# A change to a kernel

A Trainium2 kernel in raw Bass. Each change is traced through the code before it is run; then its result is given, and at the end why.

## The inputs

From the reference program:

~~~python
kernel_name = 'mk_prb_d1_jaxref_r8_b76f73'
~~~

The reference program's inputs, by name, type and shape:

~~~text
L0_attn_u: float32 [4, 512, 128]
L0_attn_W_in: float32 [128, 812]
L0_attn_W_out: float32 [256, 128]
L0_attn_dt_bias: float32 [4]
L0_attn_B_bias: float32 [4, 128]
L0_attn_C_bias: float32 [4, 128]
L0_attn_B_norm_w: float32 [128]
L0_attn_C_norm_w: float32 [128]
L0_attn_D: float32 [4]
L0_ffn_Wr: float32 [128, 16]
L0_ffn_br: float32 [16]
L0_ffn_W1: float32 [16, 128, 512]
L0_ffn_W3: float32 [16, 128, 512]
L0_ffn_W2: float32 [16, 512, 128]
L0_ffn_gamma: float32 [16, 128]
L0_ffn_beta: float32 [16, 128]
~~~

## The kernel

This version passes the check below. Parts that the changes do not touch are left out, as marked.

~~~python
import concourse.bass as bass
from concourse import mybir
from contextlib import ExitStack
def build(nc, A_u, A_Win, A_Wout, A_dtb, A_Bb, A_Cb, A_Bw, A_Cw, A_D, A_Wr, A_br, A_W1, A_W3, A_W2,
          A_gamma, A_beta, A_out):
    fp32, bf16, fp16, i32 = mybir.dt.float32, mybir.dt.bfloat16, mybir.dt.float16, mybir.dt.int32
    ALU = mybir.AluOpType
    ACT = mybir.ActivationFunctionType
    X = mybir.AxisListType.X
    P = 128
    NBATCH, SEQ, DM = A_u.shape
    NT = NBATCH * SEQ // P
    TB = SEQ // P
    T = NT * P
    NH, DS = A_Bb.shape
    DI = A_Wout.shape[0]
    HD = DI // NH
    NA = (A_Win.shape[1] - 2 * DI - 2 * DS - 3 * NH)
    NE, _, F = A_W1.shape
    FC = F // P
    TOPK = 2
    NQ = TOPK * NT
    ZX, BC = 2 * DI, 2 * DS
    NARROW = 3 * NH + NA + NE
# ... lines 25 to 27 left out
    NFULL = TOPK * T // P
    NMIX = NE // 2
    assert HALVES - 2 * NFULL <= 2 * NMIX
    NB = NFULL + NMIX
    NU = NFULL + 2 * NMIX
    DUMP = 1 + TOPK * T
    NRES = DUMP + NB * P
    SETS = 4
    HALF = 3
    SLOTS = 2 * HALF
    FIVE, MIXED = 5, 2
    assert T <= 2048 and NA == 32
    assert NB == FIVE * NMIX and 2 * NB == FIVE * NT
    PRE = 8480
# ... lines 42 to 52 stand in the diff
    SUMMED = 8
    ROWS = ((8, 10), (10, 12), (12, 14), (14, 16))
    MAGIC = 1.5 * 2.0 ** 23
# ... lines 56 to 65 left out
    with ctx:
        def sb(name, shape, dt=fp32):
            return ctx.enter_context(nc.sbuf_tensor(name, shape, dt))
        def sem(name):
            return ctx.enter_context(nc.semaphore(name))
        def sems(name, n):
            return [sem(f"{name}{j}") for j in range(n)]
        bank = [ctx.enter_context(nc.psum_tensor(f"bank{i}", [P, 512], fp32)) for i in range(8)]
# ... lines 74 to 84 left out
        ident = sb("ident", [P, P])
# ... lines 86 to 137 left out
        pre = sb("pre", [P, PRE])
        used = [0]
        def scratch(shape, dt=fp32):
            n = 1
            for s in shape[1:]:
                n *= s
            flat = pre[:, :]
            words = n if dt not in (bf16, fp16) else (n + 1) // 2
            v = flat[:, used[0]:used[0] + words]
            used[0] += words
            if dt != fp32:
                v = v.bitcast(dt)
            if len(shape) == 3:
                v = v.rearrange("p (a b) -> p a b", b=shape[2])
            if len(shape) == 4:
                v = v.rearrange("p (a b c) -> p a b c", b=shape[2], c=shape[3])
            return v
# ... lines 155 to 175 left out
        nar = scratch([P, NT, NARROW])
        turns = scratch([P, NT, NH * NA])
# ... lines 178 to 193 left out
        dtp = scratch([P, NT, NH])
# ... lines 195 to 198 left out
        oh1 = scratch([P, NT, NE])
        oh2 = scratch([P, NT, NE])
        halves = scratch([P, NE])
        pairs = scratch([P, NE])
        left = scratch([P, NE])
        ends_l = scratch([P, NE])
        limit = scratch([P, NE])
        jump = scratch([P, NE])
        top = scratch([P, 1])
# ... lines 208 to 214 stand in the diff
        s_lane = scratch([P, TOPK, NT])
        v_neg = scratch([P, NB])
# ... lines 217 to 219 left out
        both_h = scratch([P, NT, NE], bf16)
# ... lines 221 to 226 left out
        x_in = sems("x_in", NBATCH)
        win_in, small_in, rest_in, xn_out, l_out = (sem(n) for n in (
            "win_in", "small_in", "rest_in", "xn_out", "l_out"))
        e_out = sem("e_out")
        l_in, e_in = sems("l_in", len(ROWS)), sems("e_in", 2)
        consts_set, later_set, pool_step, dve_step, act_step = (sem(n) for n in (
            "consts_set", "later_set", "pool_step", "dve_step", "act_step"))
        var_ready, rstd_ready, xnA_ready, xnV_ready, xnT_psum, xnT_ready, nar_psum, nar_ready = (sem(n) for n in (
            "var_ready", "rstd_ready", "xnA_ready", "xnV_ready", "xnT_psum", "xnT_ready", "nar_psum", "nar_ready"))
        spt_ready, spe_ready, spu_ready, spl_ready, spr_ready, bete_ready, bet1_ready = (sem(n) for n in (
            "spt_ready", "spe_ready", "spu_ready", "spl_ready", "spr_ready", "bete_ready", "bet1_ready"))
        adt_ready, L_psum, L_exp, L_copied, lrow_ready, erow_ready, bet_ready, betn_psum, omb_ready, turns_ready, theta_psum, theta_ready = (
            sem(n) for n in ("adt_ready", "L_psum", "L_exp", "L_copied", "lrow_ready", "erow_ready", "bet_ready", "betn_psum", "omb_ready",
                             "turns_ready", "theta_psum", "theta_ready"))
# ... lines 241 to 250 stand in the diff
        names = ("x_psum bc_psum sq_done ms_ready rms_ready k0_ready q0_ready ang_ready"
                 " trig_ready xd_ready rot_dve rot_pool k_rot kT_psum qT_psum kT_ready qT_ready"
                 " score_psum sd_ready x_ready xs_ready gate_ready qs_ready inter_psum intra_psum state_psum bcw_ready"
                 " state_dec state_ready y_ready out_psum acc_done")
        s = {n: sem(n) for n in names.split()}
        fnames = ("blkT_psum blkT_ready h1_psum h3_psum gl_ready hm_ready y_psum"
                  " st_ready mv_ready ve_ready rstd_ready yc_ready res_ready turned_psum turned")
        f = {n: sem("f_" + n) for n in fnames.split()}
# ... lines 259 to 266 stand in the diff
        def bc(ap, n, k):
            v = ap.unsqueeze(k + 1)
            shape = list(v.shape)
            shape[k + 1] = n
            return v.to_broadcast(shape)
# ... lines 272 to 294 left out
        def blocks_of(t):
            b0 = FIVE * (t // 2) + 2 * (t % 2)
# ... lines 297 to 300 left out
        def wait_xn(eng, t):
            b = t // TB
            if b in BY_ACT:
                eng.wait_ge(xnA_ready, BY_ACT.index(b) * TB + t % TB + 1)
            else:
                eng.wait_ge(xnV_ready, (b - len(BY_ACT)) * TB + t % TB + 1)
        @block.sync
        def _(sp_):
# ... lines 309 to 312 left out
            sp_.dma_start(w_in[:, WIDE:WIDE + NARROW - NE], A_Win[:, WIDE:]).then_inc(win_in, 16)
            sp_.dma_start(w_in[:, WIDE + NARROW - NE:], A_Wr).then_inc(win_in, 16)
            def spread(dst, src, done):
                sp_.dma_start(dst, src.rearrange("(o n) -> o n", o=1).to_broadcast([P, src.shape[0]]))\
                    .then_inc(done, 16)
            spread(br[:, :], A_br, small_in)
            spread(dtb[:, :], A_dtb, small_in)
            sp_.dma_start(w_in[:, 0:WIDE], A_Win[:, 0:WIDE]).then_inc(rest_in, 16)
# ... lines 321 to 325 left out
            sp_.dma_start(w_out[:, :, :], A_Wout.rearrange("(c p) d -> p c d", p=P)).then_inc(rest_in, 16)
            xn_v = xn_dram.rearrange("(t p) d -> p t d", p=P)
            for b in range(NBATCH):
                wait_xn(sp_, (b + 1) * TB - 1)
                sp_.dma_start(xn_v[:, b * TB:(b + 1) * TB, :], xrow[:, b * TB:(b + 1) * TB, :]).then_inc(xn_out, 16)
            def load(u):
# ... lines 332 to 334 left out
                if old >= 0:
                    sp_.wait_ge(f["h3_psum"], user(old) + 1)
# ... lines 337 to 341 left out
                for v, w in ((gam, A_gamma), (shift_y, A_beta)):
                    sp_.dma_start(v[lo:hi, b % SLOTS, :], w[bass.ds(e, 1), :].to_broadcast([hi - lo, DM]))\
                        .then_inc(gam_in[b % SLOTS], 16)
                if old >= 0:
                    sp_.wait_ge(f["y_psum"], user(old) + 1)
                sp_.dma_start(w2[:, slot, :, :], A_W2[bass.ds(e, 1)].rearrange("o (c p) d -> p (o c) d", p=P))\
                    .then_inc(w2_in[slot], 16)
            sp_.wait_ge(lrow_ready, 1)
            sp_.dma_start(l_dram.rearrange("t (h i) -> (t h) i", i=P), lrow[0:NT * NH, :]).then_inc(l_out, 16)
            sp_.wait_ge(erow_ready, 1)
            sp_.dma_start(e_dram.rearrange("t (h i) -> (t h) i", i=P), erow[0:NT * NH, :]).then_inc(e_out, 16)
            sp_.wait_ge(l_out, 16)
# ... lines 354 to 356 left out
            def load_row(t):
                again(sp_, s["qs_ready"], t - 1)
                sp_.dma_start(e_row[:, t % 2, :], e_dram[t:t + 1, :].to_broadcast([P, NH * P])).then_inc(e_in[t % 2], 16)
            sp_.wait_ge(e_out, 16)
            load_row(0)
            load_row(1)
            sp_.wait_ge(blk_e_ready, 1)
            for t in range(NT):
# ... lines 365 to 372 stand in the diff
                if q == 0:
                    for b in range(NB - SLOTS, NB):
                        sp_.wait_ge(res_out[b % SLOTS], 16 * nth(b, SLOTS))
                    sp_.wait_ge(s["sd_ready"], TOPK * T // (NH * P))
                p0, p1 = PARTS[q], PARTS[q + 1]
                for k in range(TOPK):
# ... lines 379 to 381 left out
                    sp_.dma_start(dst[:, p0:p1, :], rv[:, p0:p1, :]).then_inc(res_in[q], 16)
            out_v = A_out.rearrange("b (j p) d -> p (b j) d", p=P)
            for q in range(4):
                sp_.wait_ge(fin_ready, q + 1)
                sp_.dma_start(out_v[:, PARTS[q]:PARTS[q + 1], :], acc[:, PARTS[q]:PARTS[q + 1], :])\
                    .then_inc(out_done, 16)
            sp_.wait_ge(out_done, 64)
        @block.gpsimd
        def _(pool):
            g = nc.gpsimd
            n = [0]
            def link(ins):
                n[0] += 1
                ins.then_inc(pool_step, 1)
                pool.wait_ge(pool_step, n[0])
# ... lines 397 to 408 left out
            g.affine_select(out=neg_h[:, :, :], in_=neg_h[:, :, :], compare_op=ALU.is_gt, fill=NEG, base=0,
                            pattern=[[0, NH], [1, P]], channel_multiplier=-1).then_inc(consts_set, 1)
            for b in range(NBATCH):
                c = slice(b * TB, (b + 1) * TB)
# ... lines 413 to 415 left out
                    g.tensor_tensor(nmr[:, c], negm[:, c], rx[:, c], ALU.mult).then_inc(rstd_ready, 1)
                else:
# ... lines 418 to 424 stand in the diff
            link(g.iota(val[:, NT:], [[-P, NT]], base=-1, channel_multiplier=-1, allow_small_or_imprecise_dtypes=True))
            g.tensor_copy(val_h, val)
# ... lines 427 to 431 left out
            g.tensor_tensor(sp4[:, 0], nar[:, :, 0:NH], bc(dtb[:, :], NT, 0), ALU.add)
            g.tensor_copy(sp4[:, 1], nar[:, :, NH:2 * NH]).then_inc(spt_ready, 1)
# ... lines 434 to 449 left out
            g.tensor_scalar(dtp, dt_v, INV_2PI, None, ALU.mult).then_inc(dtp_ready, 1)
# ... lines 451 to 453 left out
            pool.wait_ge(omb_ready, 1)
# ... lines 455 to 461 left out
            g.tensor_tensor(lnw[:, :, :], lnG, L_s, ALU.subtract).then_inc(lnw_ready, 1)
            for z in (wstate[:, :, :], eL[:, 2]):
# ... lines 464 to 473 stand in the diff
                pool.wait_ge(l_in[q], 16)
                rows = decay[:, t, :].rearrange("p (h i) -> p h i", i=P)
                g.affine_select(out=rows, in_=rows, compare_op=ALU.is_gt, fill=NEG,
                                base=0, pattern=[[0, NH], [1, P]], channel_multiplier=-1).then_inc(rows_cut, 1)
            def square_own(t):
                again(pool, decay_done, t)
                g.affine_select(out=own_sq[:, :, :], in_=bc(own[:, t, :], P, 1), compare_op=ALU.is_equal, fill=0.0,
                                base=0, pattern=[[0, NH], [1, P]], channel_multiplier=-1).then_inc(own_ready, 1)
            def gather(b):
                if not exists(b):
                    return
                again(pool, f["blkT_psum"], b - SLOTS + 1)
                g.indirect_dma_start(out=blk[:, b % SLOTS, :], out_offset=None, in_=xn_dram,
                                     in_offset=bass.IndirectOffsetOnAxis(ap=gidx[:, entry(b):entry(b) + 1], axis=0))\
                    .then_inc(blk_in[b % SLOTS], 16)
# ... lines 489 to 491 left out
            pool.wait_ge(xn_out, 16 * NBATCH)
            pool.wait_ge(gidx_ready, 1)
# ... lines 494 to 497 left out
            def rot_sine(t):
# ... lines 499 to 502 left out
                sn = bc(trig[:, 0, :, :], 2, 0)
                x1, x2 = kq[:, :, :, 0:NA], kq[:, :, :, NA:2 * NA]
                g.tensor_tensor(rot[:, 1], x2, sn, ALU.mult).then_inc(s["rot_pool"], 1)
                g.tensor_tensor(rot[:, 3], x1, sn, ALU.mult).then_inc(s["rot_pool"], 1)
# ... lines 507 to 517 stand in the diff
                pool.wait_ge(e_in[t % 2], 16 * (t // 2 + 1))
# ... lines 519 to 526 left out
            def store(b):
# ... lines 528 to 530 left out
                g.indirect_dma_start(out=res_dram, in_=res[:, b % HALF, :], in_offset=None,
                                     out_offset=bass.IndirectOffsetOnAxis(ap=sidx[:, entry(b):entry(b) + 1], axis=0))\
                    .then_inc(res_out[b % SLOTS], 16)
            def iteration(t, first, second, blocks):
                b0, b1, b2 = blocks
# ... lines 536 to 559 left out
        def _(pe):
# ... lines 561 to 583 left out
            for q in range(2 * NBATCH):
# ... lines 585 to 588 left out
                m(bank[Z_BANKS[q]][:, :], w_in[:, c * P:(c + 1) * P], xnT[:, b * SEQ:(b + 1) * SEQ],
                  start=True, stop=True).then_inc(z_psum, 1)
# ... lines 591 to 595 left out
            last.then_inc(tot_psum, 1)
            pe.wait_ge(bet_ready, 1)
            pe.wait_ge(z_ready, 4)
# ... lines 599 to 602 left out
            m(o4[:, :, 0:TB - 1, :], wrap[:, :], b4[:, :, 1:TB, :], start=False, stop=True).then_inc(betn_psum, 1)
# ... lines 604 to 615 left out
            pe.wait_ge(z_ready, 2 * NBATCH)
# ... lines 617 to 623 left out
                  start=False, stop=True).then_inc(arm_psum, 1)
# ... lines 625 to 632 stand in the diff
                m(bank[THETA[b]][:, :], tri, v, start=True, stop=False)
                for d in range(1, TB):
                    last = m(bank[THETA[b]][:, d * P:], ones, v[:, 0:(TB - d) * P], start=False, stop=(d == TB - 1))
# ... lines 636 to 649 left out
            def project_bc(t):
                again(pe, s["state_ready"], t - 1)
# ... lines 652 to 679 stand in the diff
            def state_product(t):
                pe.wait_ge(s["xs_ready"], t + 1)
                again(pe, s["state_ready"], t)
                for h in range(NH):
                    last = m(bank[1][:, DI + h * HD:DI + (h + 1) * HD], kq[:, 0, h, :], xs_w[:, h, :],
                             start=True, stop=True)
                last.then_inc(s["state_psum"], 1)
# ... lines 687 to 721 left out
            def turn_block(b):
                if exists(b):
                    pe.wait_ge(blk_in[b % SLOTS], 16 * nth(b, SLOTS))
                    again(pe, f["blkT_ready"], b)
                    again(pe, f["turned"], mixes(b - 2))
                    nc.tensor.transpose(bank[6][:, 0:P], blk[:, b % SLOTS, :], ident[:, :])\
                        .then_inc(f["blkT_psum"], 1)
            def up(b, n, out, done):
# ... lines 730 to 740 left out
                last.then_inc(f[done], 1)
# ... lines 742 to 750 left out
            def turn_h(b):
                if mixed(b):
                    pe.wait_ge(f["hm_ready"], b + 1)
                    pe.wait_ge(f["blkT_ready"], min(b + 3, NB))
                    for c in range(FC):
                        last = nc.tensor.transpose(bank[6][:, c * P:(c + 1) * P], hm[:, b % 2, c * P:(c + 1) * P],
                                                   ident[:, :])
                    last.then_inc(f["turned_psum"], 1)
            def down(b):
                if not exists(b):
                    return
                pe.wait_ge(f["hm_ready"], b + 1)
# ... lines 763 to 768 stand in the diff
                    if mixed(b):
                        for k, u in enumerate(sets(b)):
                            last = m(bank[7][k * H:(k + 1) * H, 0:DM], hT[:, c * P + k * H:c * P + (k + 1) * H],
                                     w2[:, u % SETS, c, :], start=(c == 0), stop=(c == FC - 1))
                    else:
                        u = sets(b)[0]
# ... lines 775 to 781 stand in the diff
                turn_block(0)
                pe.wait_ge(theta_ready, 2)
                rise(0)
                turn_block(1)
# ... lines 786 to 796 stand in the diff
                if ends_:
# ... lines 798 to 818 stand in the diff
                    rise(b1)
                    turn_h(b1 - 1)
# ... lines 821 to 823 left out
                if b1 is not None:
# ... lines 825 to 831 stand in the diff
                    turn_block(b2 + 2)
                if first:
                    state_product(t)
                if ends_:
# ... lines 836 to 838 left out
        def _(act):
            a = nc.scalar.activation
            nc.scalar.preload_act_table_set("natural_log_exp_and_others")
            for b in range(NBATCH):
# ... lines 843 to 848 left out
                if b:
                    act.wait_ge(xnT_psum, TB * b)
                    a(xnT[:, (b - 1) * SEQ:b * SEQ], bank[b - 1][:, :], ACT.Copy).then_inc(xnT_ready, 1)
            act.wait_ge(xnT_psum, TB * NBATCH)
            a(xnT[:, (NBATCH - 1) * SEQ:], bank[NBATCH - 1][:, :], ACT.Copy).then_inc(xnT_ready, 1)
            per = NT // 2
            for q in range(2):
                act.wait_ge(lg_read, q + 1)
# ... lines 857 to 859 left out
            a(bet_e, nar[:, :, 2 * NH:3 * NH], ACT.Exp, scale=-1.0).then_inc(bete_ready, 1)
# ... lines 861 to 863 left out
            a(sp_e, sp_x, ACT.Exp, scale=-1.0).then_inc(spe_ready, 1)
# ... lines 865 to 867 left out
            a(sp_r, sp_l, ACT.Exp, scale=-1.0).then_inc(spr_ready, 1)
            for q in range(2 * NBATCH):
                act.wait_ge(z_psum, q + 1)
                b, c = q // 2, q % 2
                a(gate[:, c, b * SEQ:(b + 1) * SEQ], bank[Z_BANKS[q]][:, :], ACT.Copy).then_inc(z_ready, 1)
# ... lines 873 to 875 left out
            a(omb.rearrange("p t h -> p (t h)"), bank[3][:, 0:NT * NH], ACT.Identity, bias=1.0, scale=-1.0)\
                .then_inc(omb_ready, 1)
            act.wait_ge(L_psum, 1)
            a(eL[:, :, :, :].rearrange("p a t h -> p (a t h)"), bank[2][:, 0:3 * NT * NH], ACT.Exp)\
# ... lines 880 to 885 stand in the diff
            a(erow[0:NT * NH, :], lrow[0:NT * NH, :], ACT.Exp).then_inc(erow_ready, 1)
            first_trig = trig[:, 0, :, :].rearrange("p h n -> p (h n)")
            def squares(t):
                act.wait_ge(s["bc_psum"], t + 1)
                again(act, s["k_rot"], 2 * t)
                for n in range(2):
                    a((ang[:, :], first_trig)[n] if t == 0 else flat_rot[:, n * DS:(n + 1) * DS], bank[1][:, n * DS:(n + 1) * DS], ACT.Square,
                      accum_out=ms[:, n:n + 1]).then_inc(s["sq_done"], 1)
            act.wait_ge(lnw_ready, 1)
            for t in range(NT):
                if t == SUMMED + 4:
                    squares(0)
                if t >= SUMMED:
                    act.wait_ge(rows_cut, t + 1 - SUMMED)
                else:
                    act.wait_ge(arm_psum, t + 1)
                for h in range(NH):
                    d_h = decay[:, t, h * P:(h + 1) * P]
                    last = a(d_h, d_h if t >= SUMMED else bank[ARMS[t % 3]][:, h * P:(h + 1) * P], ACT.Exp,
                             bias=lnw[:, t, h:h + 1])
                last.then_inc(decay_ready, 1)
            def sines(t):
                act.wait_ge(theta_ready, (1, 2, NBATCH, NBATCH)[t // TB])
                act.wait_ge(s["sq_done"], 2 * (t + 1) if t == 0 else 2 * t)
                a(ang[:, :], theta[:, t, :], ACT.Abs).then_inc(s["ang_ready"], 1)
                again(act, s["k_rot"], 2 * t)
                again(act, s["rot_pool"], 2 * t)
                a(trig[:, 0, :, :].rearrange("p h n -> p (h n)"), theta[:, t, :], ACT.Sin, scale=TWO_PI)
                act.wait_ge(s["ang_ready"], t + 1)
                a(trig[:, 1, :, :].rearrange("p h n -> p (h n)"), ang[:, :], ACT.Sin, scale=-TWO_PI,
                  bias=half_pi[:, 0:1]).then_inc(s["trig_ready"], 1)
            def out_kq(t):
                act.wait_ge(s["kT_psum"], t + 1)
                a(kqT[:, 0, :], bank[2][:, :], ACT.Copy).then_inc(s["kT_ready"], 1)
                act.wait_ge(s["qT_psum"], t + 1)
                a(kqT[:, 1, :], bank[3][:, :], ACT.Copy).then_inc(s["qT_ready"], 1)
            def weigh(t):
                act.wait_ge(s["x_psum"], t + 1)
                if t == 0:
                    act.wait_ge(wstate_ready, 1)
                again(act, s["state_psum"], t)
                for h in range(NH):
                    last = a(xs_w[:, h, :], bank[0][:, h * HD:(h + 1) * HD], ACT.Copy,
                             scale=wstate[:, t, h:h + 1])
                last.then_inc(s["xs_ready"], 1)
# ... lines 931 to 941 left out
            def out_block(b):
                if exists(b):
                    act.wait_ge(f["blkT_psum"], b + 1)
                    again(act, f["h3_psum"], b - 1)
                    a(blkT[:, b % 2, :], bank[6][:, 0:P], ACT.Copy).then_inc(f["blkT_ready"], 1)
            def silu(b):
                if exists(b):
                    act.wait_ge(f["h1_psum"], b + 1)
                    again(act, f["hm_ready"], b)
                    a(gl, bank[4][:, :], ACT.Silu).then_inc(f["gl_ready"], 1)
            def out_h(b):
                if mixed(b):
# ... lines 954 to 992 stand in the diff
                if first:
                    out_kq(t)
                if b2 is not None:
                    silu(b2)
            weave(iteration)
            def weigh_results(q):
                act.wait_ge(res_in[q], 16 * TOPK)
# ... lines 1000 to 1002 left out
                last.then_inc(second_ready, 1)
# ... lines 1004 to 1006 left out
        def _(dve):
            v = nc.vector
            tt, ts, stt = v.tensor_tensor, v.tensor_scalar, v.scalar_tensor_tensor
            n = [0]
            def link(ins):
                n[0] += 1
                ins.then_inc(dve_step, 1)
                dve.wait_ge(dve_step, n[0])
# ... lines 1015 to 1018 left out
            def moments(b):
# ... lines 1020 to 1026 left out
                if b in BY_ACT:
                    ts(negm[:, of(b)], mvx[:, of(b), 0], -1.0, None, ALU.mult)
                ts(vx[:, of(b)], mvx[:, of(b), 1], EPS, None, ALU.add).then_inc(var_ready, 1)
            for b in range(NBATCH):
                moments(b)
            for b in range(NBATCH):
                if b not in BY_ACT:
                    dve.wait_ge(rstd_ready, b + 1)
                    for t in range(b * TB, (b + 1) * TB):
# ... lines 1036 to 1042 stand in the diff
                dve.wait_ge(nar_psum, per * (q + 1))
                cols = bank[4 + q][:, 0:per * NARROW].rearrange("p (t c) -> p t c", c=NARROW)
                tt(lg[:, q * per:(q + 1) * per, :], cols[:, :, NARROW - NE:], bc(br[:, :], per, 0), ALU.add)\
                    .then_inc(lg_read, 1)
            dve.wait_ge(lg_read, 2)
            link(v.tensor_reduce(m1, lg, X, ALU.max))
            def pick_top(src, mx, onehot):
                link(tt(rt, src, bc(mx, NE, 1), ALU.is_equal))
# ... lines 1051 to 1054 left out
            link(stt(lg, oh1, NEG, lg, ALU.mult, ALU.add))
            link(v.tensor_reduce(m2, lg, X, ALU.max))
            pick_top(lg, m2, oh2)
            tt(both_h, oh1, oh2, ALU.add).then_inc(both_ready, 1)
            tt(m2, m2, m1, ALU.subtract).then_inc(top_in, 1)
            dve.wait_ge(bet1_ready, 1)
            v.reciprocal(bet, bet_e).then_inc(bet_ready, 1)
            dve.wait_ge(top_out, 1)
# ... lines 1063 to 1068 stand in the diff
            link(ts(pairs, halves, 0.5, -0.25, ALU.mult, ALU.add))
            link(ts(pairs, pairs, MAGIC, -MAGIC, ALU.add, ALU.add))
            v.tensor_tensor_scan(ends, pairs, zer, 0.0, ALU.add, ALU.add)
            link(stt(left, pairs, -2.0, halves, ALU.mult, ALU.add))
            link(v.tensor_tensor_scan(ends_l, left, zer, 0.0, ALU.add, ALU.add))
            ts(top, ends[:, NE - 1:NE], 2.0, 2.0 * NFULL, ALU.mult, ALU.max)
# ... lines 1075 to 1080 stand in the diff
            dve.wait_ge(pos_psum, 1)
            ranks = bank[0][:, 0:NT * NE].rearrange("p (t e) -> p t e", e=NE)
            link(tt(rt, ranks, bc(limit, NT, 0), ALU.is_gt))
# ... lines 1084 to 1089 stand in the diff
            v.tensor_reduce(slot[:, 0, :], pick, X, ALU.add)
            link(v.tensor_reduce(slot[:, 1, :], sc1, X, ALU.add))
            link(ts(s_blk, slot, 1.0 / P, -(P - 1) / (2.0 * P), ALU.mult, ALU.add))
            link(ts(s_blk, s_blk, MAGIC, -MAGIC, ALU.add, ALU.add))
            v.tensor_copy(blk_h, s_blk)
            link(stt(lan_h, s_blk, -float(P), slot, ALU.mult, ALU.add))
# ... lines 1096 to 1118 stand in the diff
            link(ts(v_min, won, -1.0, None, ALU.mult))
            link(tt(v_row, won, v_min, ALU.max))
            ts(gidx[:, :], v_row, 1.0, -1.0, ALU.max, ALU.add).then_inc(gidx_ready, 1)
            ts(v_neg, won, 0.0, float(T), ALU.is_lt, ALU.mult)
            link(stt(v_emp, won, 0.0, dump, ALU.is_equal, ALU.mult))
# ... lines 1124 to 1134 stand in the diff
                dve.wait_ge(decay_ready, t + 1)
                dve.wait_ge(own_ready, t + 1)
                tt(decay[:, t, :], decay[:, t, :], own_sq[:, :, :].rearrange("p h i -> p (h i)"), ALU.add)\
                    .then_inc(decay_done, 1)
            def mean_square(t):
                dve.wait_ge(s["sq_done"], 2 * (t + 1))
                again(dve, s["rms_ready"], t)
                ts(ms[:, :], ms[:, :], 1.0 / DS, EPS, ALU.mult, ALU.add).then_inc(s["ms_ready"], 1)
            def norm_kq(t):
# ... lines 1144 to 1146 left out
                if t == 0:
                    dve.wait_ge(theta_ready, 2)
                for q, done in enumerate(("k0_ready", "q0_ready")):
                    stt(kq[:, q], bc(bn_kq[:, q, :], NH, 0), rms[:, q:q + 1], bias_kq[:, q], ALU.mult, ALU.add)\
                        .then_inc(s[done], 1)
# ... lines 1152 to 1156 left out
            def rot_cosine(t):
# ... lines 1158 to 1162 left out
                tt(rot[:, 0], x1, cs, ALU.mult).then_inc(s["rot_dve"], 1)
                tt(rot[:, 2], x2, cs, ALU.mult).then_inc(s["rot_dve"], 1)
            def rotate(t):
# ... lines 1166 to 1168 left out
                tt(x1, rot[:, 0], rot[:, 1], ALU.subtract).then_inc(s["k_rot"], 1)
                tt(x2, rot[:, 2], rot[:, 3], ALU.add).then_inc(s["k_rot"], 1)
# ... lines 1171 to 1178 left out
            def fade(u):
# ... lines 1180 to 1182 left out
                tt(state[:, :, :], state[:, :, :], bc(eL[:, 2, u, :], HD, 1), ALU.mult).then_inc(s["state_dec"], 1)
# ... lines 1184 to 1194 left out
            def add_out(u):
                dve.wait_ge(s["out_psum"], u + 1)
                tt(acc[:, u, :], acc[:, u, :], bank[3][:, 0:DM], ALU.add).then_inc(s["acc_done"], 1)
            def product(b):
# ... lines 1199 to 1203 left out
                tt(hm[:, b % 2, :], gl, bank[5][:, :], ALU.mult).then_inc(f["hm_ready"], 1)
            def norm_y(b):
# ... lines 1206 to 1213 left out
                ts(mv[:, 1:2], mv[:, 1:2], EPS, None, ALU.add).then_inc(f["ve_ready"], 1)
                again(dve, f["res_ready"], b)
                dve.wait_ge(gam_in[b % SLOTS], gammas(b))
                stt(yc[:, :], bank[7][:, 0:DM], mv[:, 0:1], gam[:, b % SLOTS, :],
                    ALU.subtract, ALU.mult).then_inc(f["yc_ready"], 1)
            def shift_block(b):
# ... lines 1220 to 1223 left out
                dve.wait_ge(f["yc_ready"], b + 1)
                if exists(old):
# ... lines 1226 to 1251 stand in the diff
                if not first:
                    shift_block(b0 - 2)
                    norm_y(b1 - 2)
                if t >= 2:
                    add_out(t - 2)
                if first:
# ... lines 1258 to 1291 left out
            def add_results(q):
                p0, p1 = PARTS[q], PARTS[q + 1]
                dve.wait_ge(s["acc_done"], p1)
                dve.wait_ge(res_in[q], 16 * TOPK)
# ... lines 1296 to 1303 stand in the diff
            add_out(NT - 1)
            for q in range(NBATCH):
# ... lines 1306 to 1325 left out
~~~

## The check

Each version is built for the chip and then run in the instruction-level simulator with its race detector on. The run must end, and the outputs must be finite and agree with the reference within bounds. A version can fail by a data race, a semaphore race, a deadlock, NaN or inf, wrong values, a read of memory that it has not written, or a refusal by the build. The simulator fills memory that was never written with NaN and refuses most reads of bytes that still belong to an earlier tile.

## Change 1, to the kernel above

~~~diff
--- before.py
+++ after.py
@@ -42,11 +42,11 @@
     RESTS = 7
     WARM = 6
     WARM_ROUTING = 3
-    WARM_BLOCKS = 6
+    WARM_BLOCKS = 3
     ARMS = (4, 5, 7)
-    THETA = (4, 5, 2, 3)
-    ARMS_READ = (7, 8, 0, 0)
-    CUT = (0, 1, 3, 2)
+    THETA = (4, 5, 7, 3)
+    ARMS_READ = (7, 8, 6, 0)
+    CUT = (0, 1, 2, 3)
     Z_BANKS = (6, 7, 2, 3, 4, 5, 6, 7)
     EPS = 1e-5
     A_FLOOR = 1e-4
@@ -208,7 +208,7 @@
         ends = scratch([P, NE])
         base = scratch([P, NE])
         zer = scratch([P, NE])
-        at_full, at_mix, full_n, mix_n, behind = (scratch([P, 1]) for _ in range(5))
+        at_full, at_mix, full_n, mix_n, behind, from_mix = (scratch([P, 1]) for _ in range(6))
         cmp_f, cmp_m = (scratch([P, NE]) for _ in range(2))
         slot = scratch([P, TOPK, NT])
         s_blk = scratch([P, TOPK, NT])
@@ -241,10 +241,10 @@
         top_in, top_out, both_ready, pos_psum, hot_ready, perm_psum, expert_ready, expert_psum, dtp_ready = (sem(n) for n in (
             "top_in", "top_out", "both_ready", "pos_psum", "hot_ready", "perm_psum", "expert_ready", "expert_psum",
             "dtp_ready"))
-        pos_used, gidx_ready, sidx_ready, blk_e_ready = (sem(n) for n in (
-            "pos_used", "gidx_ready", "sidx_ready", "blk_e_ready"))
-        z_psum, z_ready, turns_cut, lg_read, tot_psum = (sem(n) for n in (
-            "z_psum", "z_ready", "turns_cut", "lg_read", "tot_psum"))
+        pos_used, gidx_ready, sidx_ready, blk_e_ready, ends_ready, counted = (sem(n) for n in (
+            "pos_used", "gidx_ready", "sidx_ready", "blk_e_ready", "ends_ready", "counted"))
+        z_psum, z_ready, lg_read, tot_psum = (sem(n) for n in (
+            "z_psum", "z_ready", "lg_read", "tot_psum"))
         g_ready, lng_ready, wstate_ready, lnw_ready, rows_cut, arm_psum, decay_ready, own_ready, decay_done = (
             sem(n) for n in ("g_ready", "lng_ready", "wstate_ready", "lnw_ready", "rows_cut", "arm_psum", "decay_ready", "own_ready",
                              "decay_done"))
@@ -259,8 +259,8 @@
         blk_in, gam_in, res_out = sems("f_blk_in", SLOTS), sems("f_gam_in", SLOTS), sems("f_res_out", SLOTS)
         up_in, w2_in = sems("f_up_in", SETS), sems("f_w2_in", SETS)
         res_in = sems("res_in", 4)
-        second_ready, fin_ready, fin_step, out_done = (sem(n) for n in (
-            "second_ready", "fin_ready", "fin_step", "out_done"))
+        second_ready, fin_ready, out_done = (sem(n) for n in (
+            "second_ready", "fin_ready", "out_done"))
         PARTS = (0, 4, 9, 13, NT)
         BY_ACT = (0, 1)
         block = ctx.enter_context(nc.Block())
@@ -365,8 +365,6 @@
                 for b in blocks_of(t):
                     if t >= 2 and b == blocks_of(t)[0]:
                         load_row(t)
-                    if b == 1:
-                        sp_.wait_ge(blk_in[0], 16)
                     for u in sets(b):
                         load(u)
             for q in range(4):
@@ -418,7 +416,8 @@
                     g.tensor_tensor(rx[:, c], vx[:, c], mhalf[:, c], ALU.pow).then_inc(rstd_ready, 1)
             g.iota(at_full, [[0, 1]], base=0, channel_multiplier=1, allow_small_or_imprecise_dtypes=True)
             link(g.iota(at_mix, [[0, 1]], base=NFULL, channel_multiplier=1, allow_small_or_imprecise_dtypes=True))
-            g.tensor_scalar(behind, at_mix, 0.5, None, ALU.mult)
+            link(g.tensor_scalar(behind, at_mix, 0.5, None, ALU.mult))
+            g.tensor_scalar(at_mix, at_mix, 0.5, None, ALU.add)
             g.iota(iota_l[:, :], [[1, P]], base=0, channel_multiplier=0, allow_small_or_imprecise_dtypes=True)
             g.iota(iota_k, [[1, NB]], base=0, channel_multiplier=0, allow_small_or_imprecise_dtypes=True)
             g.iota(val[:, 0:NT], [[P, NT]], base=1, channel_multiplier=1, allow_small_or_imprecise_dtypes=True)
@@ -464,10 +463,11 @@
                 for b in range(NBATCH):
                     last = g.memset(z[:, (b + 1) * TB - 1, :], 0.0)
             last.then_inc(wstate_ready, 1)
-            for t in range(NT):
-                last = g.tensor_tensor(turns[:, t, :].rearrange("p (h n) -> p h n", n=NA),
-                                       bc(nar[:, t, 3 * NH:3 * NH + NA], NH, 0), bc(dtp[:, t, :], NA, 1), ALU.mult)
-                if t % TB == TB - 1:
+            for t in range(0, NT, 2):
+                last = g.tensor_tensor(turns[:, t:t + 2, :].rearrange("p t (h n) -> p t h n", n=NA),
+                                       bc(nar[:, t:t + 2, 3 * NH:3 * NH + NA], NH, 1), bc(dtp[:, t:t + 2, :], NA, 2),
+                                       ALU.mult)
+                if t % TB == TB - 2:
                     last.then_inc(turns_ready, 1)
             def cut_rows(t):
                 q = [t0 <= t < t1 for t0, t1 in ROWS].index(True)
@@ -507,11 +507,10 @@
             gather(0)
             gather(1)
             rms_pow(0)
-            gather(2)
-            gather(3)
+            for b in range(2, SLOTS - 1):
+                gather(b)
             rot_sine(0)
-            for b in range(4, SLOTS):
-                gather(b)
+            gather(SLOTS - 1)
             pool.wait_ge(sidx_ready, 1)
             def weigh_q(t):
                 pool.wait_ge(s["qT_ready"], t + 1)
@@ -625,8 +624,6 @@
             def sum_turns(b):
                 pe.wait_ge(turns_ready, b + 1)
                 again(pe, decay_ready, ARMS_READ[b])
-                if THETA[b] == 2:
-                    pe.wait_ge(lrow_ready, 1)
                 if THETA[b] == 3:
                     pe.wait_ge(blk_e_ready, 1)
                 v = turns[:, b * TB:(b + 1) * TB, :].rearrange("p j c -> p (j c)")
@@ -652,28 +649,32 @@
                 m(bank[1][:, 0:BC], xnT[:, t * P:(t + 1) * P], w_in[:, ZX:WIDE], start=True, stop=True)\
                     .then_inc(s["bc_psum"], 1)
             for t in range(SUMMED):
+                if t == SUMMED // 2:
+                    pe.wait_ge(expert_ready, 1)
+                    pe.wait_ge(omb_ready, 1)
+                    nc.tensor.transpose(bank[3][0:1, 0:NU], full_n[0:NU], ident[0:NU, 0:NU]).then_inc(expert_psum, 1)
                 sum_decays(t)
             sum_turns(0)
             pe.wait_ge(pos_used, 1)
             project_x(0)
             project_bc(0)
             invert(0)
-            pe.wait_ge(expert_ready, 1)
-            pe.wait_ge(omb_ready, 1)
-            nc.tensor.transpose(bank[3][0:1, 0:NU], full_n[0:NU], ident[0:NU, 0:NU]).then_inc(expert_psum, 1)
             sum_turns(1)
             sum_turns(2)
             invert(1)
             sum_turns(3)
-            def turn_kq(t):
+            def turn_k(t):
                 pe.wait_ge(s["k_rot"], 2 * (t + 1))
                 if t == 0:
-                    pe.wait_ge(theta_ready, NBATCH)
+                    pe.wait_ge(lrow_ready, 1)
                 again(pe, s["sd_ready"], t)
                 for h in range(NH):
                     last = nc.tensor.transpose(bank[2][:, h * P:(h + 1) * P], kq[:, 0, h, :], ident[:, :])
                 last.then_inc(s["kT_psum"], 1)
+            def turn_q(t):
                 again(pe, s["y_ready"], t)
+                if t == 0:
+                    pe.wait_ge(theta_ready, NBATCH)
                 for h in range(NH):
                     last = nc.tensor.transpose(bank[3][:, h * P:(h + 1) * P], kq[:, 1, h, :], ident[:, :])
                 last.then_inc(s["qT_psum"], 1)
@@ -763,6 +764,8 @@
                 for u in sets(b):
                     pe.wait_ge(w2_in[u % SETS], 16 * nth(u, SETS))
                 again(pe, f["yc_ready"], b)
+                if b == 0:
+                    pe.wait_ge(theta_ready, CUT.index(2) + 1)
                 if mixed(b):
                     pe.wait_ge(f["turned"], mixes(b) + 1)
                 for c in range(FC):
@@ -775,7 +778,7 @@
                         last = m(bank[7][:, 0:DM], hm[:, b % 2, c * P:(c + 1) * P], w2[:, u % SETS, c, :],
                                  start=(c == 0), stop=(c == FC - 1))
                 last.then_inc(f["y_psum"], 1)
-            def first_blocks():
+            def begin():
                 pe.wait_ge(sidx_ready, 1)
                 for _ in range(WARM_BLOCKS):
                     m(bank[6][:, :], ones_h[:, :], neg_h[:, :, :].rearrange("p h i -> p (h i)"), start=True, stop=True)
@@ -786,11 +789,15 @@
                 rise(1)
                 turn_block(2)
                 down(0)
+                turn_block(3)
+                turn_k(0)
+                state_product(0)
+                turn_q(0)
             def iteration(t, first, second, blocks):
                 b0, b1, b2 = blocks
                 ends_ = t == NT
                 if t == 0:
-                    first_blocks()
+                    begin()
                     return
                 if first:
                     project_x(t)
@@ -798,21 +805,14 @@
                     down(b0 - 1)
                 if t >= 2:
                     project_out(t - 2)
-                if first and t > 1:
+                if first:
                     project_bc(t)
                 if b0 is not None:
                     rise(b0)
                     turn_h(b0 - 1)
-                if t == 1:
-                    turn_kq(0)
-                    turn_block(b0 + 1)
-                    down(b0 - 1)
-                    state_product(0)
-                    project_bc(t)
-                    turn_block(b0 + 2)
                 if second:
                     scores(t - 1)
-                if b0 is not None and not ends_ and t > 1:
+                if b0 is not None and not ends_:
                     down(b0 - 1)
                     turn_block(b0 + 2)
                 if b1 is not None:
@@ -825,7 +825,8 @@
                     down(b1 - 1)
                     turn_block(b1 + 2)
                 if first:
-                    turn_kq(t)
+                    turn_k(t)
+                    turn_q(t)
                 if b2 is not None:
                     rise(b2)
                     down(b2 - 1)
@@ -880,6 +881,10 @@
                 .then_inc(L_exp, 1)
             a(L_s.rearrange("p t h -> p (t h)"), bank[2][:, 0:NT * NH], ACT.Copy).then_inc(L_copied, 1)
             a(lrow[0:NT * NH, :], bank[2][0:NT * NH, 3 * NT * NH:3 * NT * NH + P], ACT.Copy).then_inc(lrow_ready, 1)
+            act.wait_ge(ends_ready, 1)
+            a(cmp_f[0:NU], ends[0:NU], ACT.Sign, scale=-1.0, bias=at_full[0:NU, 0:1], accum_out=full_n[0:NU, 0:1])
+            a(cmp_m[0:NU], ends_l[0:NU], ACT.Sign, scale=-1.0, bias=from_mix[0:NU, 0:1], accum_out=mix_n[0:NU, 0:1])\
+                .then_inc(counted, 1)
             act.wait_ge(g_ready, 1)
             a(lnG, gmax, ACT.Ln).then_inc(lng_ready, 1)
             act.wait_ge(lrow_ready, 1)
@@ -954,39 +959,34 @@
                     act.wait_ge(f["turned_psum"], mixes(b) + 1)
                     again(act, f["y_psum"], b - FIVE + 1)
                     a(hT[:, :], bank[6][:, :], ACT.Copy).then_inc(f["turned"], 1)
-            def first_blocks():
+            def begin():
+                out_block(0)
                 nc.scalar.preload_act_table_set("silu_and_others")
                 act.wait_ge(rest_in, 16 * RESTS)
-                out_block(0)
-                sines(0)
                 silu(0)
                 out_block(1)
-                weigh(0)
+                sines(0)
                 silu(1)
                 out_block(2)
+                weigh(0)
                 move_x(0)
                 gates(0)
+                out_kq(0)
             def iteration(t, first, second, blocks):
                 b0, b1, b2 = blocks
                 if t == 0:
-                    first_blocks()
+                    begin()
                     return
                 if first:
                     sines(t)
-                if t == 1:
-                    silu(b0)
-                    out_kq(0)
-                    out_block(b0 + 1)
-                if first:
                     squares(t)
                     weigh(t)
                     gates(t)
                     move_x(t)
                 for b in (b0, b1):
                     if b is not None:
-                        if t > 1 or b == b1:
-                            out_block(b + 1)
-                            silu(b)
+                        out_block(b + 1)
+                        silu(b)
                         out_h(b - 1)
                 if b2 is not None:
                     out_block(b2 + 1)
@@ -1036,7 +1036,8 @@
                         ts(xrow[:, t, :], acc[:, t, :], mvx[:, t, 0:1], rx[:, t:t + 1], ALU.subtract, ALU.mult)\
                             .then_inc(xnV_ready, 1)
             dve.wait_ge(later_set, 1)
-            tt(at_full, at_full, behind, ALU.min)
+            link(tt(at_full, at_full, behind, ALU.min))
+            ts(at_full, at_full, 0.5, None, ALU.add)
             dve.wait_ge(small_in, 16 * 2)
             per = NT // 2
             for q in range(2):
@@ -1063,6 +1064,12 @@
             link(ts(m1, e2, 1.0, None, ALU.add))
             link(v.reciprocal(wtop[:, 0, :], m1))
             link(tt(wtop[:, 1, :], wtop[:, 0, :], e2, ALU.mult))
+            def pick_experts():
+                dve.wait_ge(counted, 1)
+                ts(behind[0:NU], full_n[0:NU], NE - 0.5, -float(NE), ALU.is_gt, ALU.mult)
+                link(tt(full_n[0:NU], full_n[0:NU], mix_n[0:NU], ALU.add))
+                link(stt(full_n[0:NU], full_n[0:NU], 0.5, behind[0:NU], ALU.mult, ALU.add))
+                ts(full_n[0:NU], full_n[0:NU], float(NE), float(NE - 1), ALU.add, ALU.min).then_inc(expert_ready, 1)
             dve.wait_ge(tot_psum, 1)
             link(ts(halves, bank[1][:, 0:NE], 1.0 / H, (H - 1) / H - (H - 1) / (2.0 * H), ALU.mult, ALU.add))
             link(ts(halves, halves, MAGIC, -MAGIC, ALU.add, ALU.add))
@@ -1075,6 +1082,7 @@
             tt(base, ends, pairs, ALU.subtract)
             ts(limit, pairs, float(P), None, ALU.mult)
             link(stt(jump, ends, -2.0, ends_l, ALU.mult, ALU.add))
+            ts(from_mix, top[:, 0:1], -1.0, at_mix[:, 0:1], ALU.mult, ALU.add).then_inc(ends_ready, 1)
             link(tt(jump, jump, left, ALU.subtract))
             ts(jump, jump, top[:, 0:1], float(H), ALU.add, ALU.mult)
             link(ts(base, base, float(P), -1.0, ALU.mult, ALU.add))
@@ -1084,6 +1092,7 @@
             link(tt(rt, rt, bc(jump, NT, 0), ALU.mult))
             link(tt(posb, ranks, bc(base, NT, 0), ALU.add))
             tt(posb, posb, rt, ALU.add).then_inc(pos_used, 1)
+            pick_experts()
             dve.wait_ge(pos_used, 1)
             tt(pick, oh1, posb, ALU.mult)
             link(tt(sc1, oh2, posb, ALU.mult))
@@ -1096,23 +1105,12 @@
             def one_hots(k):
                 q0, q1 = k * NT, (k + 1) * NT
                 link(tt(row_h[:, q0:q1, :], bc(iota_k, NT, 0), bc(blk_h[:, k, :], NB, 1), ALU.is_equal))
-                if k == TOPK - 1:
+                if k == 0:
                     dve.wait_ge(expert_psum, 1)
                     v.tensor_copy(blk_e[:, :], bank[3][0:1, 0:NU]).then_inc(blk_e_ready, 1)
                 tt(row_h[:, q0:q1, :], row_h[:, q0:q1, :], bc(val_h[:, q0:q1], NB, 1), ALU.mult)
                 tt(lane_h[k], bc(iota_l, NT, 0), bc(lan_h[:, k, :], P, 1), ALU.is_equal).then_inc(hot_ready, 1)
-            def pick_experts():
-                v.tensor_scalar(cmp_f[0:NU], ends[0:NU], at_full[0:NU], None, ALU.is_le)
-                link(ts(limit[0:NU], ends_l[0:NU], top[0:NU, 0:1], None, ALU.add))
-                v.tensor_scalar(cmp_m[0:NU], limit[0:NU], at_mix[0:NU], None, ALU.is_le)
-                link(v.tensor_reduce(full_n[0:NU], cmp_f[0:NU], X, ALU.add))
-                v.tensor_reduce(mix_n[0:NU], cmp_m[0:NU], X, ALU.add)
-                link(ts(behind[0:NU], full_n[0:NU], NE - 0.5, -float(NE), ALU.is_gt, ALU.mult))
-                link(tt(mix_n[0:NU], mix_n[0:NU], behind[0:NU], ALU.add))
-                link(tt(full_n[0:NU], full_n[0:NU], mix_n[0:NU], ALU.add))
-                ts(full_n[0:NU], full_n[0:NU], float(NE - 1), None, ALU.min).then_inc(expert_ready, 1)
             one_hots(0)
-            pick_experts()
             one_hots(1)
             dve.wait_ge(perm_psum, 1)
             won = bank[6][:, 0:NB]
@@ -1124,11 +1122,10 @@
             link(tt(v_row, v_row, v_emp, ALU.add))
             tt(sidx[:, :], v_row, v_neg, ALU.add).then_inc(sidx_ready, 1)
             def cut_turns(b):
-                sums, done = bank[THETA[b]], CUT.index(b)
+                sums = bank[THETA[b]]
                 dve.wait_ge(theta_psum, b + 1)
                 cut = turns[:, b * TB:(b + 1) * TB, :].rearrange("p j c -> p (j c)") if b >= 2 else cut_[b]
-                ts(cut, sums[:, :], MAGIC, -MAGIC, ALU.add, ALU.add).then_inc(turns_cut, 1)
-                dve.wait_ge(turns_cut, done + 1)
+                link(ts(cut, sums[:, :], MAGIC, -MAGIC, ALU.add, ALU.add))
                 tt(theta[:, b * TB:(b + 1) * TB, :].rearrange("p j c -> p (j c)"), sums[:, :], cut,
                    ALU.subtract).then_inc(theta_ready, 1)
             def diagonal(t):
@@ -1226,26 +1223,25 @@
                     dve.wait_ge(res_out[old % SLOTS], 16 * nth(old, SLOTS))
                 stt(res[:, b % HALF, :], yc, rstd[:, 0:1], shift_y[:, b % SLOTS, :], ALU.mult, ALU.add)\
                     .then_inc(f["res_ready"], 1)
-            def first_blocks():
+            def begin():
                 mean_square(0)
-                cut_turns(0)
+                for b in range(NBATCH - 1):
+                    cut_turns(b)
                 dve.wait_ge(rest_in, 16 * RESTS)
                 dve.wait_ge(theta_psum, NBATCH)
                 weigh_bc(0)
-                cut_turns(1)
                 norm_kq(0)
                 product(0)
+                cut_turns(NBATCH - 1)
                 rot_cosine(0)
-                cut_turns(3)
                 rotate(0)
-                cut_turns(2)
                 product(1)
                 diagonal(0)
                 diagonal(1)
             def iteration(t, first, second, blocks):
                 b0, b1, b2 = blocks
                 if t == 0:
-                    first_blocks()
+                    begin()
                     return
                 if b0 is not None:
                     norm_y(b0 - 2)
@@ -1296,8 +1292,7 @@
                 for t in range(p0, p1):
                     last = stt(acc[:, t, :], d[:, t * DM:(t + 1) * DM], wtop[:, 0, t:t + 1], acc[:, t, :],
                                ALU.mult, ALU.add)
-                last.then_inc(fin_step, 1)
-                dve.wait_ge(fin_step, q + 1)
+                link(last)
                 dve.wait_ge(second_ready, q + 1)
                 both = acc[:, p0:p1, :].rearrange("p t d -> p (t d)")
                 tt(both, both, d[:, T + p0 * DM:T + p1 * DM], ALU.add).then_inc(fin_ready, 1)
~~~

### Trace

1. Hunks, in the diff's order:
   - Constants: WARM_BLOCKS 3, THETA batch 2 to bank 7, ARMS_READ, CUT.
   - Scratch: `from_mix` added. Semaphores: `ends_ready`, `counted` in; `turns_cut`, `fin_step` out.
   - Sync: the `blk_in[0]` wait is removed.
   - Pool: `at_mix` +0.5, `turns` products in pairs, gather order.
   - PE: expert transpose moves into the `sum_decays` loop; `lrow_ready` wait moves; `turn_kq` is split; `down(0)` gains a theta wait; `begin` and `iteration` are reordered.
   - ACT: two Sign activations with accumulators; order of `begin` and `iteration`.
   - DVE: `at_full` +0.5, `pick_experts` rewritten and moved, `blk_e` copy in `one_hots(0)`, cuts 0,1,2 first, `link` for two semaphores.

2. Constants. NFULL = 2·NT, and NB = NFULL+NMIX = 5·NMIX with 2·NB = 5·NT. T ≤ 2048 permits NT=16, NFULL=32, NMIX=8, NE=16, NB=40, NU=48, TB=4. ARMS gives t=0..7 on banks 4,5,7,4,5,7,4,5. The last uses are t=6 (bank 4), 7 (bank 5) and 5 (bank 7), so `decay_ready` 7, 8, 6 match ARMS_READ.

3. Does bank 7 stay clean after theta 2? `sum_turns(2)` waits for `decay_ready` 6. DVE reads the bank in `cut_turns(2)`. The next printed writer is `down(0)`, which waits `CUT.index(2) + 1` = 3; cuts run 0,1,2, so `theta_ready` 3 means batch 2 has been read. Later `down` calls follow on PE. Closed.

4. Banks 2 and 3. Bank 2's `lrow_ready` wait left `sum_turns` and stands in `turn_k(0)`; ACT performs the `eL` and `L_s` reads before the lrow copy in its strict FIFO. Bank 3 holds omb, then the expert row, then theta 3, then qT. The transpose waits `omb_ready`, `sum_turns(3)` waits `blk_e_ready`, and `turn_q(0)` waits `theta_ready` ≥ NBATCH. Each hand-over has a line.

5. Can PE at t=4 of `sum_decays` deadlock on `expert_ready`? DVE needs `tot_psum`, `pos_psum` and `counted`. Everything in PE from the loop on is printed and contains no pos matmul, so that matmul was issued before. ACT reaches Sign after `lrow_ready`, needing `ends_ready`, which DVE raises before waiting `pos_psum`. PE's t=3 needs the decay of t=0, for which ACT must pass Sign; `ends_ready` does not depend on PE's loop. The producer of `top_out` is left out; no printed ACT line after Sign raises it. No cycle is visible.

6. Expert arithmetic. Sign(at_full−ends) summed over 16 gives 2nf−16, likewise 2nm−16. Then 0.5·(sum)+behind+16 = nf+nm+behind. `behind` is −16 when 2nf−16 > 15.5, so only at nf=16. The clamp to 15 remains. For mix, `from_mix` = 32+p+0.5−top matches `ends_l + top <= at_mix`; with p=31 and top=64 it is −0.5, so every sign is −1 and nm=0.

7. Does Sign ever see zero? `at_full` = min(p, (32+p)/2)+0.5. For p<32 it is a half-integer, safe. For odd p≥33 it is b+1 with b=(31+p)/2, an integer, so `ends == b+1` gives 0 where the old compare counted it false. That needs total ends above 32. `pairs` is floor(halves/2), roughly a rounding of count/128, so totals of 33 or 34 can occur. With total 33, p=33: the last expert alone at 33 gives nf=15 plus 0.5 = 15.5, and the `min` with 15 restores 15. An inner expert at b+1 would give nf+0.5, say 14.5, left to the integer conversion; experts with no pairs at the tail could add further halves. A fault therefore needs a rarer distribution: a total well over 32 ending on particular values, or empty tail experts. This is a residual risk, not a certain failure.

8. Ordering around these values. `top` is written unlinked, but the linked `jump` follows it on DVE before `from_mix` reads it. `ends` and `ends_l` precede linked instructions too. `at_mix` is rewritten after the linked `behind` read, before the pool's later linked iota, and DVE waits `later_set`. `full_n` and `mix_n` are read behind `counted`. In `pick_experts` the link on the sum comes after `behind` on the same engine, so `stt` reads a finished value. `limit` is no longer overwritten. `pos_used` is raised by the preceding instruction and still waited on.

9. Pool pairs: turns[:, t:t+2] is [P,2,NH,NA]; nar with `bc(...,NH,1)` is [P,2,NH,NA] and dtp with `bc(...,NA,2)` is the same. `t % TB == TB - 2` fires at t=2,6,10,14: four increments, each after its batch.

10. `begin`, run by hand.
    - PE turns block 0, waits theta 2, and rises 0 into banks 4 and 5, both already cut.
    - turn_block(1) needs out_block(0), first in ACT. rise(1) needs silu(0) and product(0). DVE's product(0) follows cuts 0,1,2, weigh_bc and norm_kq, none waiting on PE beyond `theta_psum` 4, issued before `begin`.
    - turn_block(2) needs out_block(1). down(0) needs hm 1 and theta 3.
    - turn_block(3) needs out_block(2), which follows sines(0) and silu(1); silu(1) needs only rise(1).
    - turn_k(0) needs k_rot 2: the pool's rot_sine follows gathers 2..4, whose slots are fresh. state_product(0) needs weigh(0).
    The chain ends.

11. Iteration 1: is bank 1 safe when `project_bc(1)` goes early with only `again(state_ready, 0)`? Readers of bc(0) finished before `k_rot` 2, awaited in `turn_k(0)`. The read of state product 0 is in omitted DVE lines. The order state_product(t−1), project_bc(t) was already used, at t=1 as well. ACT runs squares(1), out_block(3), silu(2), while PE runs project_bc(1), rise(2), turn_block(4): blocks 0..3 were turned, so the steady pattern fits.

12. Cuts 1 and 2 now precede weigh_bc(0). Where `cut_[b]` lives is left out; `norm_kq(0)` waits `theta_ready` 2, met after cut 1. Links replace `turns_cut` and `fin_step` one for one. Sync's removed wait guarded no printed buffer; slot reuse is guarded in `load`. `from_mix` adds one word to PRE, whose total cannot be formed.

13. Weighing: no certain fault was found. The riskiest new access is bank 7 shared by theta 2 and `down(0)`, closed by `pe.wait_ge(theta_ready, CUT.index(2) + 1)`. The main doubt is Sign at zero for odd mixed units, mostly absorbed by the clamp, then the unseen lines. The forecast is a pass.

Verdict before the run: it passes the check (chance of passing: 75 in 100).

### Result

The version passed the check. It also gave the right result on a Trainium2 chip.

## Why change 1 passed

A near version failed with a data race:

~~~text
RaceCondition: Single-core race (core 0)
READ(pre) without proper synchronization with prior op WRITE(pre) which is DVE instruction #77, but this READ is only synchronized with DVE instructions through #76.
Prior Instruction I-5204 : DVE TensorScalarPtr wait:S[dve_step]>=29 out=[dt.float32@pre_set+7836:[[8480, 128], [1, 1]]] in=[dt.float32@pre_set+7852:[[8480, 128], [1, 1]], 2, 64] op0=AluOpType.mult reverse0=False op1=AluOpType.max reverse1=False apply_transpose=False is_tensor_scalar_addr=False is_scalar_tensor_tensor=False is_tensor_tensor_scan=False negate_second_output=False 
[cut]
~~~

From that version to this one:

~~~diff
--- before.py
+++ after.py
@@ -1082,6 +1082,6 @@
             tt(base, ends, pairs, ALU.subtract)
             ts(limit, pairs, float(P), None, ALU.mult)
+            link(stt(jump, ends, -2.0, ends_l, ALU.mult, ALU.add))
             ts(from_mix, top[:, 0:1], -1.0, at_mix[:, 0:1], ALU.mult, ALU.add).then_inc(ends_ready, 1)
-            link(stt(jump, ends, -2.0, ends_l, ALU.mult, ALU.add))
             link(tt(jump, jump, left, ALU.subtract))
             ts(jump, jump, top[:, 0:1], float(H), ALU.add, ALU.mult)
~~~

The easiest place to break is the new read of `top`. `ts(top, ends[:, NE - 1:NE], 2.0, 2.0 * NFULL, ALU.mult, ALU.max)` has no link, and neither have `base` and `limit` after it. The new `ts(from_mix, top[:, 0:1], ...)` reads `top`.

In the passing version `link(stt(jump, ends, -2.0, ends_l, ALU.mult, ALU.add))` stands between them. It increments `dve_step` and makes DVE wait for that value. `jump` comes after `top` in DVE's FIFO, so the wait covers `top`, `base` and `limit` too.

The near version had `from_mix` before that link. The message's prior write, DVE #77, has op0 mult, op1 max and scalars 2 and 64. That is `top` with NFULL 32. The reader was synchronized only through #76, likely the linked `ends_l` scan. The cut message does not name the reader, but `from_mix` is the likely one, since only its place differs.

The deciding rule is in the message: a read needs synchronization with the write even on the same engine. The Trainium skill's Vector engine page agrees that DRAIN does not make a same-engine read-after-write safe. It also reports that one intervening DVE op removed the stale read in its measured cases. The near version had two in between, so harm on a chip is unclear and not run.

The trace in hindsight. The forecast was right. Step 8 decided it: "the linked `jump` follows it on DVE before `from_mix` reads it". Step 13 ranked bank 7 as the riskiest access, whereas the near version broke at `top`.

Step 5 is false in "Everything in PE from the loop on is printed": stretches after the loop are left out, lines 687 to 721 and 742 to 750 among them. Step 10 is false in "silu(1) needs only rise(1)": `silu` also has `again(act, f["hm_ready"], b)`, which concerns product(0).

Steps 5, 10, 11 and 12 rest partly on left-out bodies such as `sum_decays`, `rise`, `weigh_bc` and the home of `cut_[b]`. The pass settles the deadlock and space doubts. It does not settle Step 7's zero of Sign for inputs other than the tested ones.

To carry over. When a new instruction is put among unlinked DVE writes, check that a link or semaphore wait covering the write of each operand stands before it, since an instruction moved one place across that link can lose the cover.
